# A change to a kernel

A Trainium2 kernel in raw Bass. Each change is traced through the code before it is run; then its result is given, and at the end why.

## The inputs

From the reference program:

~~~python
kernel_name = 'mk_adaln_ffn_d1_seqx_r8_3f3190'
~~~

The reference program's inputs, by name, type and shape:

~~~text
x: float32 [8, 256, 128]
cond_8: float32 [8, 8]
L0_cond_skill_gate: float32 [8, 128, 512]
L0_cond_skill_up: float32 [8, 128, 512]
L0_cond_skill_down: float32 [8, 512, 128]
L0_cond_shared_gate: float32 [128, 512]
L0_cond_shared_up: float32 [128, 512]
L0_cond_shared_down: float32 [512, 128]
L0_ffn_shared_w1: float32 [256, 128]
L0_ffn_shared_w2: float32 [128, 256]
L0_ffn_expert_w1: float32 [8, 256, 128]
L0_ffn_expert_w2: float32 [8, 128, 256]
L0_ffn_router_w: float32 [8, 128]
L0_ffn_ln_gamma: float32 [128]
L0_ffn_ln_beta: float32 [128]
~~~

## The kernel

This version passes the check below. Parts that the changes do not touch are left out, as marked.

~~~python
from contextlib import ExitStack
import concourse.bass as bass
from concourse import mybir
P = 128
ALU = mybir.AluOpType
ACT = mybir.ActivationFunctionType
F32 = mybir.dt.float32
F16 = mybir.dt.float16
U32 = mybir.dt.uint32
AX = mybir.AxisListType.X
WS = 256.0
LN_EPS = 1e-5
MIN_SCALE = 1e-5
def span(start, size):
    return slice(start, start + size) if isinstance(start, int) else bass.ds(start, size)
def moe_adaln_ffn(nc, x, cond, g_w, u_w, d_w, sg_w, su_w, sd_w, fs1, fs2, fe1, fe2, router, gamma, beta, out):
    B, S, D = x.shape
    E, _, I = g_w.shape
    NE, F, _ = fe1.shape
    assert (B, S, D, E, I, NE, F) == (8, 256, P, 8, 512, 8, 256)
    T = B * S
    BT = 2 * S
    NB = T // BT
    NT = BT // P
    NJ = S // P
    W = 3 * I
    SH = E
    NF = NE + 1
    FC = F // P
    K2 = 2
    F2_DVE = 8
    DOWN_LAG = 3
    SHQ = 2 * B
    NQ = SHQ + 4 * B
    PARTS = [(0, NT), (NT, NT), (2 * NT, NT), (3 * NT, NJ), (3 * NT + NJ, NJ)]
    TT = NB * NT
    X_PIECES = [(0, NJ), (NJ, NJ), (NT, NT), (2 * NT, NT), (3 * NT, NT)]
    X_BY_STEP = {0: 1, 2: 2, 4: 3, 8: 4, 12: 5}
    X_BESIDE = {0: 1, 2: 2, 5: 3, 9: 4}
    SPLIT_PARTS = [[] for _ in range(3)] + [[(k // 3, k % 3) for k in (2 * s, 2 * s + 1)] for s in range(12)] + [[]]
    STATISTICS_AT = [(1, 3), (2, 2), (3, 2)]
    NORM_AT = [(1, 6), (2, 4), (3, 4)]
    FEATURES_AT = [(2, 0), (2, 5), (3, 6)]
    LOGITS_AT = [(2, 1), (2, 6), (3, 7)]
    NG = 2
    G0 = [0, 2 * NT]
    GN = [2 * NT, NT + NJ]
    GP = [2, 4]
    GT = [n + NE - 1 for n in GN]
    DN = TT - NJ
    RUNS = [[3, 3, 2], [3, 3]]
    PIECES = [(0, 0, 3), (0, 3, 6), (0, 6, 8), (1, 8, 10), (1, 10, 12), (1, 12, 13), (1, 13, 14)]
    TILE_UNITS = [(0, 0, 4), (0, 4, 4), (0, 8, 4), (0, 12, 3), (1, 0, 4), (1, 4, 3), (1, 7, 3), (1, 10, 3)]
    assert all(sum(n for g, _, n in TILE_UNITS if g == h) == GT[h] for h in range(NG))
    UNITS = ([("shared", n) for n in range(3)] + [("tiles", j) for j in range(4)] + [("shared", 3)]
             + [("tiles", j) for j in range(4, 8)] + [("dense", d) for d in range(NE // 2)])
    TU = [UNITS.index(("tiles", j)) for j in range(len(TILE_UNITS))]
    LAST_SHARED = UNITS.index(("shared", NB - 1))
    SPLITS = [u for u, (kind, _) in enumerate(UNITS) if kind != "dense"]
    RING = [u for u in SPLITS if u != LAST_SHARED]
    sorted_dram = [nc.dram_tensor(f"sorted_scratch{g}", (GT[g] * P, D), F32, kind="Internal").ap() for g in range(NG)]
    routed_dram = [nc.dram_tensor(f"routed_scratch{g}", (GT[g] * P, D), F32, kind="Internal").ap() for g in range(NG)]
    with ExitStack() as ctx:
        def sb(name, shape, dt=F32):
            return ctx.enter_context(nc.sbuf_tensor(name, shape, dt))
        def sem(name):
            return ctx.enter_context(nc.semaphore(name))
        def group_units(g):
            return [j for j, (h, _, _) in enumerate(TILE_UNITS) if h == g]
# ... lines 70 to 72 left out
        earlier = sb("earlier", [P, P], F16)
# ... lines 74 to 91 left out
        SH_SLOT = 4
        SLOTS = [3, 1, 0, 2, SH_SLOT, 3, 1, 0]
# ... lines 94 to 97 left out
        at = NF * F + NF * F // 2
# ... lines 99 to 129 left out
        shared = sb("shared", [P, T])
# ... lines 131 to 138 left out
        h_all = sb("h_all", [P, T])
# ... lines 140 to 165 left out
        hsT = [sb(f"hsT{r}", [P, BT]) for r in range(2)]
        routed = sb("routed", [P, TT, D])
        def bank(name):
            return ctx.enter_context(nc.psum_tensor(name, [P, 512], F32))
# ... lines 170 to 175 left out
        ps_z = [ps_gate[0], ps_up[0]]
        ps_y = [ps_gate[1], ps_up[1]]
        ps_hT = ps_out
        x_in = [sem(f"x_in{n}") for n in range(len(X_PIECES))]
        shared_in = [sem(f"shared_in{n}") for n in range(3)]
        expert_in = [sem("expert_in_even"), sem("expert_in_odd")]
# ... lines 182 to 226 left out
        cleared = sem("cleared")
        scattered = [[sem(f"scattered{g}_{r}") for r in range(len(RUNS[g]))] for g in range(NG)]
        gathered = [sem(f"gathered{k}") for k in range(len(PIECES))]
        abs_done = sem("abs_done")
        thr_done = sem("thr_done")
        tstep = sem("tstep")
        tern_done = sem("tern_done")
        wq_dve = sem("wq_dve")
        wq_pool = sem("wq_pool")
        second_dve = sem("second_dve")
        second_pool = sem("second_pool")
        tern_in = [sem("tern_in_shared"), sem("tern_in_routed")]
        w2t_done = sem("w2t_done")
        w2_done = sem("w2_done")
        hs_in = [sem(f"hs_in{j}") for j in range(len(TILE_UNITS))]
        ht_done = sem("ht_done")
        ht_taken = sem("ht_taken")
        hx_hi = sem("hx_hi")
        hx_done = sem("hx_done")
        z_done = sem("z_done")
        silu_done = sem("silu_done")
        y_done = sem("y_done")
        y_taken = sem("y_taken")
        dense_step = sem("dense_step")
        gates_done = sem("gates_done")
        y_stored = [sem(f"y_stored{g}") for g in range(NG)]
        gate_tanh = sem("gate_tanh")
        gstep = sem("gstep")
        prob_done = sem("prob_done")
        out_ready = sem("out_ready")
        out_stored = sem("out_stored")
        block = ctx.enter_context(nc.Block())
        def w_cols(e, part, col):
            return span(e * (2 * W) + (part * W + col), P)
        def raw_cols(slot, part):
            return region[:, span(slot * W + part * I, I)]
        def raw_down(slot):
            return raw_cols(slot, 2).rearrange("p (c d) -> p c d", d=D)
        def w_hi(e, col, size):
            return span(e * (2 * W) + col, size)
        def w_lo(e, col, size):
            return span(e * (2 * W) + (W + col), size)
        def spread(ap, n):
            return ap.unsqueeze(2).broadcast_to([P, ap.shape[1], n])
        def over_rows(ap, n):
            return ap.unsqueeze(1).broadcast_to([P, n, ap.shape[1]])
        def part_cols(part):
            first, tiles = PARTS[part]
            return [(first + t, slice((first + t) % NT * P, ((first + t) % NT + 1) * P)) for t in range(tiles)]
        def c_tile(t):
            return c_sb[:, t % (2 * NT) * P:(t % (2 * NT) + 1) * P]
        def unit_rows(j):
            _, first, tiles = TILE_UNITS[j]
            return slice(first * P, (first + tiles) * P)
        def hx_of(u):
            return hx_last if u == LAST_SHARED or UNITS[u][0] == "dense" else hx16[RING.index(u) % 2]
        def split_no(u):
            return SPLITS.index(u if UNITS[u][0] != "dense" else LAST_SHARED)
        @block.sync
        def _(sp):
            def load_x(n):
                first, tiles = X_PIECES[n]
                b, nb = first // NJ, tiles // NJ
                sp.dma_start(x_tok[:, first * P:(first + tiles) * P].rearrange("p (b r) -> p b r", b=nb),
                             x[b:b + nb].rearrange("b (p j) d -> p b (j d)", j=NJ)).then_inc(x_in[n], 16)
            def load_expert(e):
                slot, done = SLOTS[e], expert_in[e % 2]
                if e >= 2:
                    sp.wait_ge(done, 48 * (e // 2))
                users = [at for at in range(e) if SLOTS[at] == slot]
                if users:
                    sp.wait_ge(wlo_done, users[-1] + 1)
                if slot == SH_SLOT:
                    sp.wait_ge(shared_split, 2)
                sp.dma_start(raw_cols(slot, 0), g_w[e]).then_inc(done, 16)
                sp.dma_start(raw_cols(slot, 1), u_w[e]).then_inc(done, 16)
                sp.dma_start(raw_down(slot), d_w[e].rearrange("(c p) d -> p c d", p=P)).then_inc(done, 16)
# ... lines 304 to 331 left out
            for f in range(NF):
                sp.wait_ge(tern_done, f + 1)
                for c in range(FC):
                    cols = slice(f * F + c * P, f * F + (c + 1) * P)
                    sp.dma_start(tern1T[:, cols], tern1[:, cols], transpose=True).then_inc(tern_in[f > 0], 16)
            def load_sorted(j):
                g, _, n = TILE_UNITS[j]
                for r, n_run in enumerate(RUNS[g]):
                    sp.wait_ge(scattered[g][r], 16 * n_run)
                sp.dma_start(hs_sb[j][:, 0:n, :],
                             sorted_dram[g][unit_rows(j)].rearrange("(i p) d -> p i d", p=P)).then_inc(hs_in[j], 16)
            def store_routed(j):
                g, _, n = TILE_UNITS[j]
                sp.wait_ge(y_taken, TU[j] + 1)
                sp.dma_start(routed_dram[g][unit_rows(j)].rearrange("(i p) d -> p i d", p=P),
                             y_sb[j][:, 0:n, :]).then_inc(y_stored[g], 16)
            for j in group_units(0):
                load_sorted(j)
            sp.wait_ge(out_taken, B)
            for j in group_units(1):
                load_sorted(j)
            for j in range(len(TILE_UNITS)):
                store_routed(j)
            def store(first, n, ready, count):
                sp.wait_ge(ready, count)
                sp.dma_start(out[first:first + n].rearrange("b (p j) d -> p b (j d)", j=NJ),
                             x_tok[:, first * S:(first + n) * S].rearrange("p (b r) -> p b r", b=n)
                             ).then_inc(out_stored, 16)
            store(0, 3, out_ready, 2)
            store(3, 1, out_ready, 3)
            store(4, 1, out_ready, 4)
            store(B - 1, 1, y_taken, len(UNITS))
            store(5, 1, out_ready, 5)
            store(6, 1, out_ready, 7)
            sp.wait_ge(out_stored, 16 * 6)
        @block.tensor
        def _(pe):
            def gate_up(Q, e):
                half, batch = Q % 2, Q // 2 if Q < SHQ else (Q - SHQ) // 4
                xs = slice(batch * S, (batch + 1) * S)
                for bank_, base, used, done in ((ps_gate[half], 0, gelu_done, gate_done),
                                                (ps_up[half], I, prod_done, gu_done)):
                    if Q >= 2:
                        pe.wait_ge(used, Q - 1)
                    if Q == 0:
                        pe.wait_ge(shared_split, 1 + base // I)
                    for m in range(2):
                        col = base + (2 * half + m) * P
                        dst = bank_[:, m * S:(m + 1) * S]
                        pe.matmul(dst, w16[:, w_cols(e, 0, col)], x16[:, 0, xs], start=True, stop=False)
                        pe.matmul(dst, w16[:, w_cols(e, 0, col)], x16[:, 1, xs], start=False, stop=False)
                        last = pe.matmul(dst, w16[:, w_cols(e, 1, col)], x16[:, 0, xs], start=False, stop=True)
                    last.then_inc(done, 1)
            def down_shared(Q):
                batch, first = Q // 2, Q % 2 == 0
                if first and batch >= 2:
                    pe.wait_ge(shared_taken, batch - 1)
                if Q == 0:
                    pe.wait_ge(shared_in[2], 32)
                pe.wait_ge(prod_done, Q + 1)
                for t in range(NJ):
                    for m in range(2):
                        last = pe.matmul(ps_out[batch % 2][:, t * P:(t + 1) * P],
                                         a32[:, Q % 4, m * S + t * P:m * S + (t + 1) * P],
                                         sd_32[Q % 2][:, m * P:(m + 1) * P], start=first and t == m == 0,
                                         stop=not first and t == m == 1)
                last.then_inc(down_done, 1)
            def down(Q, e):
                batch, first, final = (Q - SHQ) // 4, Q % 4 == 0, Q % 4 == 3
                if first:
                    if batch < 2:
                        pe.wait_ge(shared_taken, B + batch - 1)
                    else:
                        pe.wait_ge(out_taken, batch - 1)
                pe.wait_ge(alo_done, Q - SHQ + 1)
                for t in range(NJ):
                    dst = ps_out[batch % 2][:, t * P:(t + 1) * P]
                    for m in range(2):
                        col = 2 * I + (2 * (Q % 2) + m) * P
                        hi, lo = (a16[:, Q % 4, part, m * S + t * P:m * S + (t + 1) * P] for part in range(2))
                        pe.matmul(dst, hi, w16[:, w_cols(e, 0, col)], start=first and t == m == 0, stop=False)
                        pe.matmul(dst, hi, w16[:, w_cols(e, 1, col)], start=False, stop=False)
                        last = pe.matmul(dst, lo, w16[:, w_cols(e, 0, col)], start=False, stop=final and t == m == 1)
                last.then_inc(down_done, 1)
            def x_transpose(n):
                pe.wait_ge(x_in[n], 16)
                if n >= 2:
                    pe.wait_ge(xlo_done, n - 1)
                first, tiles = X_PIECES[n]
                for t in range(tiles):
                    last = pe.transpose(x_bank[n][:, t * P:(t + 1) * P],
                                        x_tok[:, (first + t) * P:(first + t + 1) * P], ident[:, :])
                last.then_inc(xt_done, 1)
            def to_features(part, bank_free, count):
                pe.wait_ge(norm_done, part + 1)
                pe.wait_ge(bank_free, count)
                for t, cols in part_cols(part):
                    last = pe.transpose(ps_b[:, cols], norm[:, t, :], ident[:, :])
                last.then_inc(t2_done, 1)
            def logits(part):
                at = PARTS[part][0] % NT * P
                pe.wait_ge(h_done, part + 1)
                for i, (t, _) in enumerate(part_cols(part)):
                    last = pe.matmul(ps_b[:, at + i * NE:at + (i + 1) * NE], h_all[:, t * P:(t + 1) * P],
                                     routerT[:, :], start=True, stop=True)
                last.then_inc(logits_done, 1)
            def second_weights(k, bank_, bank_free, count):
                pe.wait_ge(bank_free, count)
                for f in range(2 * k, min(2 * k + 2, NF)):
                    if f < F2_DVE:
                        pe.wait_ge(wq_dve, f + 1)
                    else:
                        pe.wait_ge(wq_pool, f - F2_DVE + 1)
                    for c in range(FC):
                        last = pe.transpose(bank_[:, (f % 2) * F + c * P:(f % 2) * F + (c + 1) * P],
                                            f2_raw[:, f * F + c * P:f * F + (c + 1) * P], ident[:, :])
                last.then_inc(w2t_done, 1)
            def ranks(g):
                pe.wait_ge(chosen_done, GP[g])
                wide = (GN[g] + 1) * NE
                picks = chosen_e[g][:, :, :].rearrange("p t e -> p (t e)")
                pe.matmul(ps_b[:, 0:wide], earlier[:, :], picks, start=True, stop=False)
                for s in range(1, GN[g] + 1):
                    last = pe.matmul(ps_b[:, s * NE:wide], ones[:, :], picks[:, 0:wide - s * NE], start=False,
                                     stop=s == GN[g])
                last.then_inc(rank_done, 1)
            def chosen(m):
                at = (m // 2) * 8 + m % 2
                return pe.value_load(top_i[0:1, at:at + 1], min_val=0, max_val=E - 1)
            def warm_up(n):
                for _ in range(n):
                    pe.matmul(ps_out[1][:, 0:2 * P], zeros16[:, 0:P], zeros16[:, :], start=True, stop=True)
# ... lines 464 to 482 left out
            for Q in range(SHQ, NQ):
                i, q = divmod(Q - SHQ, 8)
                gate_up(Q, experts[Q])
                if Q % 2 == 1 and Q < NQ - 1:
                    experts += [chosen((Q - SHQ) // 2 + 1)] * 2
                if (i, q) == (1, 2):
                    second_weights(0, ps_a, xlo_done, len(X_PIECES))
                if (i, q) == (2, 2):
                    second_weights(1, ps_a, w2_done, 1)
# ... lines 492 to 504 left out
                if Q - DOWN_LAG < SHQ:
                    down_shared(Q - DOWN_LAG)
                else:
                    down(Q - DOWN_LAG, experts[Q - DOWN_LAG])
            def sorted_T(j):
                n = TILE_UNITS[j][2]
                pe.wait_ge(hs_in[j], 16)
                if j >= 2:
                    pe.wait_ge(ht_taken, j - 1)
                else:
                    pe.wait_ge(out_taken, B - 1 + j)
                for t in range(n):
                    last = pe.transpose(ps_hT[j % 2][:, t * P:(t + 1) * P], hs_sb[j][:, t, :], ident[:, :])
                last.then_inc(ht_done, 1)
            tile_experts = {}
            def experts_of(g):
                pe.wait_ge(tiles_ready, g + 1)
                _, tile_experts[g] = nc.values_load_multi_w_load_instructions(
                    tile_e[g][0:1, :], engines=[mybir.EngineType.PE], min_val=1, max_val=NE, bass_reorder=False,
                    skip_runtime_bounds_check_because="tile_tables takes the minimum of a count and NE - 1, and adds 1")
            def tile_expert(j, t):
                g, first, _ = TILE_UNITS[j]
                return tile_experts[g][first + t]
            def first_layer(u):
                kind, at = UNITS[u]
                hx = hx_of(u)
                pe.wait_ge(hx_done, split_no(u) + 1)
                if kind == "shared":
                    pe.wait_ge(tern_in[0], 16 * FC)
                else:
                    pe.wait_ge(tern_in[1], 16 * FC * NE)
                for k in range(2):
                    if u == 0:
                        pe.wait_ge((gelu_done, prod_done)[k], NQ - 1)
                    else:
                        pe.wait_ge(silu_done, 2 * u + k - 1)
                    if kind == "shared":
                        for part in range(2):
                            last = pe.matmul(ps_z[k][:, :], tern1T[:, k * P:(k + 1) * P], hx[:, part, :],
                                             start=part == 0, stop=part == 1)
                    elif kind == "dense":
                        f = 2 * at + k + 1
                        for c in range(FC):
                            for part in range(2):
                                last = pe.matmul(ps_z[k][:, c * S:(c + 1) * S],
                                                 tern1T[:, f * F + c * P:f * F + (c + 1) * P], hx[:, part, S:2 * S],
                                                 start=part == 0, stop=part == 1)
                    else:
                        for t in range(2 * k, min(2 * k + 2, TILE_UNITS[at][2])):
                            for c in range(FC):
                                w = tern1T[:, bass.ds(tile_expert(at, t) * F + c * P, P)]
                                col = (t % 2) * F + c * P
                                for part in range(2):
                                    last = pe.matmul(ps_z[k][:, col:col + P], w, hx[:, part, t * P:(t + 1) * P],
                                                     start=part == 0, stop=part == 1)
                    last.then_inc(z_done, 1)
            def second_layer(u):
                kind, at = UNITS[u]
                pe.wait_ge(w2_done, 1 if kind == "shared" else 5)
                if u < 2:
                    pe.wait_ge((gelu_done, prod_done)[u], NQ)
                else:
                    pe.wait_ge(y_taken, u - 1)
                pe.wait_ge(silu_done, 2 * u + 2)
                for t in range(TILE_UNITS[at][2] if kind == "tiles" else NT):
                    for c in range(FC):
                        if kind == "shared":
                            s = s_sb[(2 * u + c) % 4][:, t * P:(t + 1) * P]
                            w = w2q[:, c * P:(c + 1) * P]
                        elif kind == "dense":
                            s = s_sb[(2 * u + t // NJ) % 4][:, c * S + t % NJ * P:c * S + (t % NJ + 1) * P]
                            f = 2 * at + t // NJ + 1
                            w = w2q[:, f * F + c * P:f * F + (c + 1) * P]
                        else:
                            col = (t % 2) * F + c * P
                            s = s_sb[(2 * u + t // 2) % 4][:, col:col + P]
                            w = w2q[:, bass.ds(tile_expert(at, t) * F + c * P, P)]
                        last = pe.matmul(ps_y[u % 2][:, t * P:(t + 1) * P], s, w, start=c == 0, stop=c == FC - 1)
                last.then_inc(y_done, 1)
            first_layer(0)
            down(NQ - 3, experts[NQ - 3])
            down(NQ - 2, experts[NQ - 2])
            first_layer(1)
            down(NQ - 1, experts[NQ - 1])
            to_features(3, ldif_done, 3)
            sorted_T(0)
            second_layer(0)
            logits(3)
            first_layer(2)
            sorted_T(1)
            ranks(1)
            second_layer(1)
            experts_of(0)
            for u in range(TU[0], len(UNITS)):
                if u == LAST_SHARED:
                    sorted_T(4)
                if u == TU[7] + 1:
                    second_layer(u - 1)
                first_layer(u)
                if u == LAST_SHARED:
                    experts_of(1)
                    sorted_T(5)
                elif u + 2 in TU[2:4] + TU[6:]:
                    sorted_T(TU.index(u + 2))
                if u == TU[1]:
                    to_features(4, slots_ready, 2)
                if u == TU[2]:
                    logits(4)
                if u != TU[7] + 1:
                    second_layer(u - 1)
            second_layer(len(UNITS) - 1)
        @block.scalar
        def _(act):
# ... lines 618 to 623 left out
            def shared_hi(part):
                act.wait_ge(shared_in[part], 16)
                act.activation(w16[:, w_hi(SH, part * I, I)], raw_cols(SH_SLOT, part), ACT.Copy,
                               scale=WS).then_inc(whi_done, 1)
            def x_hi(n):
                act.wait_ge(xt_done, n + 1)
                first, tiles = X_PIECES[n]
                act.activation(x16[:, 0, first * P:(first + tiles) * P], x_bank[n][:, 0:tiles * P],
                               ACT.Copy).then_inc(xhi_done, 1)
            def expert_hi(e, part):
                act.wait_ge(expert_in[e % 2], 48 * (e // 2 + 1))
                act.activation(w16[:, w_hi(e, part * I, I)], raw_cols(SLOTS[e], part), ACT.Copy,
                               scale=WS).then_inc(whi_done, 1)
            def gelu(Q):
                act.wait_ge(gate_done, Q + 1)
                if Q >= 2:
                    act.wait_ge(prod_done, Q - 1)
                act.activation(g_sb[:, Q % 2, :], ps_gate[Q % 2][:, :], ACT.Gelu_apprx_tanh,
                               scale=1.0 / WS).then_inc(gelu_done, 1)
            def act_part_hi(Q):
                act.wait_ge(prod_done, Q + 1)
                act.wait_ge(down_done, Q - 3)
                act.activation(a16[:, Q % 4, 0, :], a_sb[:, Q % 2, :], ACT.Copy).then_inc(ahi_done, 1)
# ... lines 647 to 649 left out
            def take_shared(b):
                act.wait_ge(down_done, 2 * b + 2)
                act.activation(shared[:, b * S:(b + 1) * S], ps_out[b % 2][:, 0:S], ACT.Copy,
                               scale=1.0 / WS).then_inc(shared_taken, 1)
            for Q in range(SHQ):
                gelu(Q)
                if Q % 2 == 1 and Q >= 5:
                    take_shared((Q - 5) // 2)
                if Q in X_BESIDE:
# ... lines 659 to 665 left out
            def abs_sums(f):
                if f >= 1:
                    act.wait_ge(abs_done, f)
                for c in range(FC):
                    act.activation(abs_junk[:, c * P:(c + 1) * P], f1_raw[:, (f * FC + c) * P:(f * FC + c + 1) * P],
                                   ACT.Abs, scale=1.0 / D, accum_out=sums[:, 3 * f + c:3 * f + c + 1])
                act.activation(abs_junk[:, F:2 * F], f2_raw[:, f * F:(f + 1) * F], ACT.Abs, scale=1.0 / F,
                               accum_out=sums[:, 3 * f + FC:3 * f + FC + 1]).then_inc(abs_done, 1)
            def second_weights(k, bank_):
                cols = slice(2 * k * F, min(2 * k + 2, NF) * F)
                act.wait_ge(w2t_done, k + 1)
                act.activation(w2q[:, cols], bank_[:, 0:cols.stop - cols.start], ACT.Copy).then_inc(w2_done, 1)
            def normalise(part):
                act.wait_ge(rstd_done, part + 1)
                for t, _ in part_cols(part):
                    last = act.activation(norm[:, t, :], c_tile(t), ACT.Identity,
                                          bias=shift[:, t % NT:t % NT + 1], scale=rstd[:, t % NT:t % NT + 1])
                last.then_inc(norm_done, 1)
            def features(part):
                first, tiles = PARTS[part]
                act.wait_ge(t2_done, part + 1)
                act.activation(h_all[:, first * P:(first + tiles) * P],
                               ps_b[:, first % NT * P:(first % NT + tiles) * P], ACT.Identity, bias=beta_sb[:, :],
                               scale=gamma_sb[:, :]).then_inc(h_done, 1)
# ... lines 690 to 721 left out
            def sorted_features(j):
                n = TILE_UNITS[j][2] * P
                act.wait_ge(ht_done, j + 1)
                if j >= 2:
                    act.wait_ge(hx_done, split_no(TU[j - 2]) + 1)
                act.activation(hsT[j % 2][:, 0:n], ps_hT[j % 2][:, 0:n], ACT.Identity, bias=beta_sb[:, :],
                               scale=gamma_sb[:, :]).then_inc(ht_taken, 1)
            def silu(u):
                kind, at = UNITS[u]
                if u >= 2:
                    act.wait_ge(y_done, u - 1)
                if kind == "tiles":
                    g, first, n = TILE_UNITS[at]
# ... lines 735 to 763 left out
            for u in range(TU[0], len(UNITS)):
# ... lines 765 to 767 left out
                if u == TU[5]:
                    act.wait_ge(ldif_done, len(PARTS))
                    act.activation(lth[:, :, :], ldif[:, :, :], ACT.Tanh, scale=0.5).then_inc(gate_tanh, 1)
                if u + 2 in TU[2:]:
                    sorted_features(TU.index(u + 2))
        @block.vector
        def _(dve):
            def weight_lo(e, slot, part):
                return dve.scalar_tensor_tensor(out=w16[:, w_lo(e, part * I, I)], in0=raw_cols(slot, part),
                                                scalar=WS, in1=w16[:, w_hi(e, part * I, I)],
                                                op0=ALU.mult, op1=ALU.subtract)
            def x_lo(n):
                dve.wait_ge(xhi_done, n + 1)
                first, tiles = X_PIECES[n]
                cols = slice(first * P, (first + tiles) * P)
                dve.tensor_tensor(x16[:, 1, cols], x_bank[n][:, 0:tiles * P], x16[:, 0, cols],
                                  ALU.subtract).then_inc(xlo_done, 1)
# ... lines 785 to 790 left out
            def choose_experts(b):
                dve.max(top_v[:, b, :], cond_sb[:, b, :]).then_inc(pick, 1)
                dve.wait_ge(pick, 2 * b + 1)
                dve.max_index(top_i[:, b * 8:(b + 1) * 8], top_v[:, b, :], cond_sb[:, b, :]).then_inc(pick, 1)
            def product(Q, weight):
                dst = a32[:, Q % 4, :] if Q < SHQ else a_sb[:, Q % 2, :]
                dve.wait_ge(gelu_done, Q + 1)
                dve.wait_ge(gu_done, Q + 1)
                if 4 <= Q < SHQ:
                    dve.wait_ge(down_done, Q - 3)
                if Q >= SHQ + 2:
                    dve.wait_ge(alo_done, Q - SHQ - 1)
                dve.scalar_tensor_tensor(out=dst, in0=g_sb[:, Q % 2, :], scalar=weight,
                                         in1=ps_up[Q % 2][:, :], op0=ALU.mult, op1=ALU.mult).then_inc(prod_done, 1)
            def act_part_lo(Q):
                dve.wait_ge(ahi_done, Q - SHQ + 1)
                dve.wait_ge(down_done, Q - 3)
                dve.tensor_tensor(a16[:, Q % 4, 1, :], a_sb[:, Q % 2, :], a16[:, Q % 4, 0, :],
                                  ALU.subtract).then_inc(alo_done, 1)
# ... lines 810 to 832 left out
            def take_batch(b):
                n = b // 2
                dve.wait_ge(down_done, SHQ + 4 * b + 4)
                if n >= 2:
                    dve.wait_ge(norm_done, n - 1)
                dve.scalar_tensor_tensor(out=c_sb[:, b % 4 * S:(b % 4 + 1) * S], in0=ps_out[b % 2][:, 0:S],
                                         scalar=1.0 / (WS * WS), in1=shared[:, b * S:(b + 1) * S],
                                         op0=ALU.mult, op1=ALU.add).then_inc(out_taken, 1)
            def statistics(part):
                first, tiles = PARTS[part]
                cols = slice(first % NT, first % NT + tiles)
                dve.wait_ge(out_taken, (first + tiles) // NJ)
                for t, _ in part_cols(part):
                    last = dve.bn_stats(stats[:, t % NT, :], c_tile(t))
                last.then_inc(stats_done, 1)
                dve.wait_ge(stats_done, 2 * part + 1)
                for t, _ in part_cols(part):
                    last = dve.bn_aggr(mean_var[:, t % NT, :], stats[:, t % NT, :])
                last.then_inc(stats_done, 1)
                dve.wait_ge(stats_done, 2 * part + 2)
                if part >= 1:
                    dve.wait_ge(rstd_done, min(part, 3))
                dve.tensor_scalar(var_e[:, cols], mean_var[:, cols, 1], LN_EPS, None, ALU.add)
                dve.tensor_scalar(neg_mean[:, cols], mean_var[:, cols, 0], -1.0, None, ALU.mult).then_inc(var_done, 1)
            def choose(part):
                first, n = PARTS[part]
                at = first % NT * P
                lg = ps_b[:, at:at + n * NE].rearrange("p (t e) -> p t e", e=NE)
                mine = ldif[:, first:first + n, :]
                if first >= DN:
                    picks = dense_e[:, :, :]
                else:
                    g = int(first >= G0[1])
                    picks = chosen_e[g][:, first - G0[g]:first - G0[g] + n, :]
                dve.wait_ge(logits_done, part + 1)
                dve.tensor_reduce(lmax[:, 0:n], lg, AX, ALU.max).then_inc(lmax_done, 1)
                dve.wait_ge(lmax_done, part + 1)
                dve.tensor_tensor(mine, lg, spread(lmax[:, 0:n], NE), ALU.subtract).then_inc(ldif_done, 1)
                dve.wait_ge(ldif_done, part + 1)
                dve.scalar_tensor_tensor(out=score[:, 0:n, :], in0=mine, scalar=0.0, in1=rank_desc[:, 0:n, :],
                                         op0=ALU.is_ge, op1=ALU.mult).then_inc(score_done, 1)
                dve.wait_ge(score_done, part + 1)
                dve.tensor_reduce(smax[:, 0:n], score[:, 0:n, :], AX, ALU.max).then_inc(smax_done, 1)
                dve.wait_ge(smax_done, part + 1)
                dve.tensor_tensor(picks, score[:, 0:n, :], spread(smax[:, 0:n], NE),
                                  ALU.is_equal).then_inc(chosen_done, 1)
            SS = 10
            def sort(g):
                n = GN[g]
                picks = chosen_e[g][:, 0:n, :]
                rank = ps_b[:, 0:n * NE].rearrange("p (t e) -> p t e", e=NE)
                count = ps_b[:, n * NE:(n + 1) * NE]
                dve.wait_ge(sort_const, 1)
                dve.wait_ge(rank_done, g + 1)
                dve.tensor_tensor(over[:, :, 0:n], spread(count, n), tile_start[:, :, 0:n],
                                  ALU.is_gt).then_inc(sstep, 1)
                dve.wait_ge(sstep, SS * g + 1)
                dve.tensor_reduce(n_tiles[:, :], over[:, :, 0:n], AX, ALU.add).then_inc(sstep, 1)
                dve.wait_ge(sstep, SS * g + 2)
                dve.tensor_tensor(n_below[:, :, :], over_rows(n_tiles[:, :], NE), below_e[:, :, :],
                                  ALU.mult).then_inc(sstep, 1)
                dve.wait_ge(sstep, SS * g + 3)
                dve.tensor_reduce(first_tile[:, :], n_below[:, :, :], AX, ALU.add).then_inc(sstep, 1)
                dve.wait_ge(sstep, SS * g + 4)
                dve.tensor_tensor(end_tile[:, :], first_tile[:, :], n_tiles[:, :], ALU.add)
                dve.scalar_tensor_tensor(out=place[:, 0:n, :], in0=over_rows(first_tile[:, :], n), scalar=float(P),
                                         in1=rank, op0=ALU.mult, op1=ALU.add).then_inc(sstep, 1)
                dve.wait_ge(sstep, SS * g + 5)
                dve.tensor_tensor(place[:, 0:n, :], place[:, 0:n, :], picks, ALU.mult).then_inc(sstep, 1)
                dve.wait_ge(sstep, SS * g + 6)
                dve.tensor_reduce(slot_f[:, 0:n], place[:, 0:n, :], AX, ALU.add).then_inc(sstep, 1)
                dve.wait_ge(sstep, SS * g + 7)
                dve.tensor_scalar(slot_u[g][:, :], slot_f[:, 0:n], 0.0, None, ALU.add).then_inc(slots_ready, 1)
            def tile_tables(g):
                tiles = GT[g]
                dve.tensor_tensor(past[:, 0:tiles, 1:NE + 1], tile_no[:, 0:tiles, :], over_rows(end_tile[:, :], tiles),
                                  ALU.is_ge).then_inc(sstep, 1)
                dve.wait_ge(sstep, SS * g + 8)
                dve.tensor_reduce(tile_f[:, 0:tiles], past[:, 0:tiles, 1:NE + 1], AX, ALU.add)
                dve.tensor_tensor(tile_is[:, 0:tiles, :], past[:, 0:tiles, 0:NE], past[:, 0:tiles, 1:NE + 1],
                                  ALU.subtract).then_inc(sstep, 1)
                dve.wait_ge(sstep, SS * g + 9)
                dve.tensor_scalar(tile_e[g][:, :], tile_f[:, 0:tiles], float(NE - 1), 1.0, ALU.min,
                                  ALU.add).then_inc(tiles_ready, 1)
                of_expert = scales[:, 3:3 * NF].rearrange("p (e k) -> p e k", k=3)
                dve.wait_ge(thr_done, NF)
                for c in range(FC):
                    last = dve.tensor_tensor(tile_sc[:, c, 0:tiles, :], tile_is[:, 0:tiles, :],
                                             over_rows(of_expert[:, :, c], tiles), ALU.mult)
                last.then_inc(sstep, 1)
                dve.wait_ge(sstep, SS * g + 10)
                for c in range(FC):
                    last = dve.tensor_reduce(tile_scale[g][:, c, :], tile_sc[:, c, 0:tiles, :], AX, ALU.add)
                last.then_inc(tile_scales, 1)
            def split(u):
                kind, at = UNITS[u]
                dst, no = hx_of(u), split_no(u)
                if kind == "shared":
                    n, src = BT, h_all[:, at * BT:(at + 1) * BT]
                    dve.wait_ge(h_done, len(PARTS) if u == LAST_SHARED else at + 1)
                else:
                    n = TILE_UNITS[at][2] * P
                    src = hsT[at % 2][:, 0:n]
                    dve.wait_ge(ht_taken, at + 1)
                if u in RING and RING.index(u) >= 2:
                    dve.wait_ge(z_done, 2 * RING[RING.index(u) - 2] + 2)
                dve.tensor_copy(dst[:, 0, 0:n], src).then_inc(hx_hi, 1)
                dve.wait_ge(hx_hi, no + 1)
                dve.tensor_tensor(dst[:, 1, 0:n], src, dst[:, 0, 0:n], ALU.subtract).then_inc(hx_done, 1)
            def add_shared(u):
                n = UNITS[u][1]
                mine = x_tok[:, n * BT:(n + 1) * BT]
                dve.wait_ge(y_done, u + 1)
                dve.tensor_tensor(mine, ps_y[u % 2][:, :], mine, ALU.add).then_inc(y_taken, 1)
            def take_routed(u):
                j = UNITS[u][1]
                n = TILE_UNITS[j][2]
                dve.wait_ge(y_done, u + 1)
                dve.tensor_copy(y_sb[j][:, 0:n, :].rearrange("p i d -> p (i d)"),
                                ps_y[u % 2][:, 0:n * P]).then_inc(y_taken, 1)
            def add_dense(u):
                d = UNITS[u][1]
                dve.wait_ge(gates_done, 1)
                dve.wait_ge(y_done, u + 1)
                dve.wait_ge(y_taken, u)
                for k in range(2):
                    for t in range(NJ):
                        mine = x_tok[:, (DN + t) * P:(DN + t + 1) * P]
                        y = ps_y[u % 2][:, (k * NJ + t) * P:(k * NJ + t + 1) * P]
                        last = dve.scalar_tensor_tensor(out=mine, in0=y, scalar=gate[:, t, 2 * d + k:2 * d + k + 1],
                                                        in1=mine, op0=ALU.mult, op1=ALU.add)
                    if k == 0:
                        last.then_inc(dense_step, 1)
                        dve.wait_ge(dense_step, d + 1)
                last.then_inc(y_taken, 1)
            def round_second(f):
                two = slice(3 * f + FC, 3 * f + 3)
                f2 = f2_raw[:, f * F:(f + 1) * F]
                dve.wait_ge(thr_done, f + 1)
                for sign, (dst, op) in enumerate(((above2, ALU.is_gt), (below2, ALU.is_lt))):
                    last = dve.tensor_scalar(dst[:, :], f2, halves[:, sign, two], scales[:, two], op, ALU.mult)
                last.then_inc(second_dve, 1)
                dve.wait_ge(second_dve, f + 1)
                dve.tensor_tensor(f2, above2[:, :], below2[:, :], ALU.subtract).then_inc(wq_dve, 1)
                dve.wait_ge(wq_dve, f + 1)
            seconds = [(0, 3), (0, 5), (0, 7), (1, 1), (1, 4), (1, 7), (2, 3), (2, 5)]
            dve.wait_ge(pick, 2 * B + 2)
            for Q in range(SHQ, NQ):
# ... lines 981 to 983 left out
                if Q > SHQ:
                    act_part_lo(Q - 1)
                if i >= 1 and q == 2:
                    take_batch(2 * i - 1)
                if (i, q) == (3, 5):
                    split(1)
                if (i, q) in STATISTICS_AT:
                    statistics(STATISTICS_AT.index((i, q)))
# ... lines 992 to 995 left out
                if (i, q) == (2, 4):
                    split(0)
                if (i, q) == (3, 0):
                    sort(0)
                if q == 6:
                    take_batch(2 * i)
                if (i, q) == (3, 6):
                    statistics(3)
                if (i, q) in seconds:
                    round_second(seconds.index((i, q)))
            def take(u):
                kind, _ = UNITS[u]
                if kind == "tiles":
                    take_routed(u)
                elif kind == "shared":
                    add_shared(u)
                else:
                    add_dense(u)
            act_part_lo(NQ - 1)
            choose(2)
            split(2)
            take_batch(B - 1)
            statistics(4)
            split(TU[0])
            choose(3)
            take(0)
            sort(1)
            split(TU[1])
            take(1)
            take(2)
            def routing():
                dve.wait_ge(gate_tanh, 1)
                dve.tensor_scalar(lden[:, :, :], lth[:, :, :], -1.0, 1.0, ALU.mult, ALU.add).then_inc(gstep, 1)
                dve.wait_ge(gstep, 1)
                dve.reciprocal(lden[:, :, :], lden[:, :, :]).then_inc(gstep, 1)
                dve.wait_ge(gstep, 2)
                dve.scalar_tensor_tensor(out=lex[:, :, :], in0=lth[:, :, :], scalar=1.0, in1=lden[:, :, :],
                                         op0=ALU.add, op1=ALU.mult).then_inc(gstep, 1)
                dve.wait_ge(gstep, 3)
                dve.tensor_reduce(lsum[:, :], lex[:, :, :], AX, ALU.add).then_inc(gstep, 1)
                dve.wait_ge(gstep, 4)
                dve.reciprocal(prob[:, :], lsum[:, :]).then_inc(prob_done, 1)
                dve.wait_ge(prob_done, 1)
                dve.wait_ge(chosen_done, len(PARTS))
                dve.tensor_tensor(gate[:, :, :], dense_e[:, :, :], spread(prob[:, DN:TT], NE),
                                  ALU.mult).then_inc(gates_done, 1)
            def finish(k):
                _, first, last_tile = PIECES[k]
                dve.wait_ge(gathered[k], 16 * (last_tile - first))
                for t in range(first, last_tile):
                    mine = x_tok[:, t * P:(t + 1) * P]
                    last = dve.scalar_tensor_tensor(out=mine, in0=routed[:, t, :], scalar=prob[:, t:t + 1], in1=mine,
                                                    op0=ALU.mult, op1=ALU.add)
                last.then_inc(out_ready, 1)
            for u in range(TU[0], len(UNITS)):
                kind, at = UNITS[u]
                if u + 2 in SPLITS:
                    split(u + 2)
                if u == TU[1]:
                    tile_tables(1)
                if u == TU[4]:
                    choose(4)
                if u == TU[6]:
                    routing()
                take(u)
                if kind == "dense" and at == 0:
                    finish(0)
                    finish(1)
                elif kind == "dense" and at < 3:
                    finish(at + 1)
            for k in range(4, len(PIECES)):
                finish(k)
        @block.gpsimd
        def _(pool):
            pool.memset(zeros[:, :], 0.0).then_inc(zeros_done, 1)
            pool.memset(ident[:, :], 0.0).then_inc(const_step, 1)
            pool.wait_ge(const_step, 1)
            pool.affine_select(out=ident[:, :], in_=ident[:, :], compare_op=ALU.not_equal, fill=1.0, base=0,
                               pattern=[[-1, P]], channel_multiplier=1).then_inc(const_step, 1)
            pool.wait_ge(const_step, 2)
            for e in range(NE):
                pool.memset(rank_desc[:, :, e], float(NE - e))
            pool.memset(neg_half[:, :], -0.5).then_inc(const_step, 1)
            pool.wait_ge(const_step, 3)
            pool.memset(ones[:, :], 1.0).then_inc(const_done, 1)
            pool.memset(below_e[:, :, :], 1.0).then_inc(const_step, 1)
            for g in range(NG):
                pool.memset(chosen_e[g][:, :, :], 0.0)
            pool.memset(past[:, :, :], 1.0)
# ... lines 1085 to 1094 left out
            pool.wait_ge(expert_in[0], 48)
            pool.tensor_scalar(w16[:, w_hi(0, 0, W)], region[:, SLOTS[0] * W:(SLOTS[0] + 1) * W], WS, None,
                               ALU.mult).then_inc(e0_hi, 1)
            def round_first(f):
                all3 = slice(3 * f, 3 * f + 3)
                pool.wait_ge(abs_done, f + 1)
                pool.tensor_scalar(scales[:, all3], sums[:, all3], MIN_SCALE, None, ALU.max).then_inc(tstep, 1)
                pool.wait_ge(tstep, 2 * f + 1)
                for sign in range(2):
                    last = pool.tensor_scalar(halves[:, sign, all3], scales[:, all3], 0.5 - sign, None, ALU.mult)
                last.then_inc(thr_done, 1)
                pool.wait_ge(thr_done, f + 1)
                for sign, (dst, op) in enumerate(((above1, ALU.is_gt), (below1, ALU.is_lt))):
                    for c in range(FC):
                        cols = slice(f * F + c * P, f * F + (c + 1) * P)
                        last = pool.tensor_scalar(dst[:, c * P:(c + 1) * P], f1_raw[:, cols],
                                                  halves[:, sign, 3 * f + c:3 * f + c + 1], None, op)
                last.then_inc(tstep, 1)
                pool.wait_ge(tstep, 2 * f + 2)
# ... lines 1114 to 1116 left out
            def round_second(f):
                two = slice(3 * f + FC, 3 * f + 3)
                f2 = f2_raw[:, f * F:(f + 1) * F]
                for sign, (dst, op) in enumerate(((above2p, ALU.is_gt), (below2p, ALU.is_lt))):
                    last = pool.tensor_scalar(dst[:, :], f2, halves[:, sign, two], scales[:, two], op, ALU.mult)
                last.then_inc(second_pool, 1)
                pool.wait_ge(second_pool, f - F2_DVE + 1)
                pool.tensor_tensor(f2, above2p[:, :], below2p[:, :], ALU.subtract).then_inc(wq_pool, 1)
                pool.wait_ge(wq_pool, f - F2_DVE + 1)
            def deviation(part):
                first, tiles = PARTS[part]
                cols = slice(first % NT, first % NT + tiles)
                pool.wait_ge(var_done, part + 1)
                if part >= 1:
                    pool.wait_ge(norm_done, min(part, 3))
                pool.tensor_tensor(rstd[:, cols], var_e[:, cols], neg_half[:, cols], ALU.pow).then_inc(pow_done, 1)
                pool.wait_ge(pow_done, part + 1)
                pool.tensor_tensor(shift[:, cols], neg_mean[:, cols], rstd[:, cols], ALU.mult).then_inc(rstd_done, 1)
            def scatter(g, r):
                for t in range(sum(RUNS[g][:r]), sum(RUNS[g][:r + 1])):
                    pool.indirect_dma_start(out=sorted_dram[g],
                                            out_offset=bass.IndirectOffsetOnAxis(ap=slot_u[g][:, t:t + 1], axis=0),
                                            in_=norm[:, G0[g] + t, :], in_offset=None).then_inc(scattered[g][r], 16)
            def gather(k):
                g, first, last_tile = PIECES[k]
                pool.wait_ge(y_stored[g], 16 * len(group_units(g)))
                for t in range(first, last_tile):
                    at = t - G0[g]
                    pool.indirect_dma_start(out=routed[:, t, :], out_offset=None, in_=routed_dram[g],
                                            in_offset=bass.IndirectOffsetOnAxis(ap=slot_u[g][:, at:at + 1], axis=0)
                                            ).then_inc(gathered[k], 16)
# ... lines 1148 to 1170 left out
_INS = ["x", "cond_8", "L0_cond_skill_gate", "L0_cond_skill_up", "L0_cond_skill_down", "L0_cond_shared_gate",
        "L0_cond_shared_up", "L0_cond_shared_down", "L0_ffn_shared_w1", "L0_ffn_shared_w2", "L0_ffn_expert_w1",
        "L0_ffn_expert_w2", "L0_ffn_router_w", "L0_ffn_ln_gamma", "L0_ffn_ln_beta"]
def kernel(**inputs):
# ... lines 1175 to 1179 left out
    for name in _INS:
        a = np.ascontiguousarray(inputs[name])
        arrays[f"in_{name}"] = a
        args.append(nc.dram_tensor(f"in_{name}", a.shape, mybir.dt.from_np(a.dtype), kind="ExternalInput").ap())
    out = nc.dram_tensor("out", arrays["in_x"].shape, F32, kind="ExternalOutput").ap()
# ... lines 1185 to 1188 left out
~~~

## The check

Each version is built for the chip and then run in the instruction-level simulator with its race detector on. The run must end, and the outputs must be finite and agree with the reference within bounds. A version can fail by a data race, a semaphore race, a deadlock, NaN or inf, wrong values, a read of memory that it has not written, or a refusal by the build. The simulator fills memory that was never written with NaN and refuses most reads of bytes that still belong to an earlier tile.

## Change 1, to the kernel above

~~~diff
--- before.py
+++ after.py
@@ -246,6 +246,7 @@
         z_done = sem("z_done")
         silu_done = sem("silu_done")
         y_done = sem("y_done")
+        y_half = sem("y_half")
         y_taken = sem("y_taken")
         dense_step = sem("dense_step")
         gates_done = sem("gates_done")
@@ -360,8 +361,8 @@
             store(0, 3, out_ready, 2)
             store(3, 1, out_ready, 3)
             store(4, 1, out_ready, 4)
+            store(5, 1, out_ready, 5)
             store(B - 1, 1, y_taken, len(UNITS))
-            store(5, 1, out_ready, 5)
             store(6, 1, out_ready, 7)
             sp.wait_ge(out_stored, 16 * 6)
         @block.tensor
@@ -558,15 +559,16 @@
                                     last = pe.matmul(ps_z[k][:, col:col + P], w, hx[:, part, t * P:(t + 1) * P],
                                                      start=part == 0, stop=part == 1)
                     last.then_inc(z_done, 1)
-            def second_layer(u):
+            def second_layer(u, tiles=None):
                 kind, at = UNITS[u]
+                n = TILE_UNITS[at][2] if kind == "tiles" else NT
                 pe.wait_ge(w2_done, 1 if kind == "shared" else 5)
                 if u < 2:
                     pe.wait_ge((gelu_done, prod_done)[u], NQ)
                 else:
                     pe.wait_ge(y_taken, u - 1)
                 pe.wait_ge(silu_done, 2 * u + 2)
-                for t in range(TILE_UNITS[at][2] if kind == "tiles" else NT):
+                for t in tiles or range(n):
                     for c in range(FC):
                         if kind == "shared":
                             s = s_sb[(2 * u + c) % 4][:, t * P:(t + 1) * P]
@@ -580,7 +582,10 @@
                             s = s_sb[(2 * u + t // 2) % 4][:, col:col + P]
                             w = w2q[:, bass.ds(tile_expert(at, t) * F + c * P, P)]
                         last = pe.matmul(ps_y[u % 2][:, t * P:(t + 1) * P], s, w, start=c == 0, stop=c == FC - 1)
-                last.then_inc(y_done, 1)
+                    if kind == "dense" and t == NJ - 1:
+                        last.then_inc(y_half, 1)
+                    if t == n - 1:
+                        last.then_inc(y_done, 1)
             first_layer(0)
             down(NQ - 3, experts[NQ - 3])
             down(NQ - 2, experts[NQ - 2])
@@ -588,11 +593,12 @@
             down(NQ - 1, experts[NQ - 1])
             to_features(3, ldif_done, 3)
             sorted_T(0)
-            second_layer(0)
+            second_layer(0, range(NJ))
             logits(3)
-            first_layer(2)
+            second_layer(0, range(NJ, NT))
             sorted_T(1)
             ranks(1)
+            first_layer(2)
             second_layer(1)
             experts_of(0)
             for u in range(TU[0], len(UNITS)):
@@ -924,21 +930,30 @@
                 for c in range(FC):
                     last = dve.tensor_reduce(tile_scale[g][:, c, :], tile_sc[:, c, 0:tiles, :], AX, ALU.add)
                 last.then_inc(tile_scales, 1)
-            def split(u):
+            def split_source(u):
                 kind, at = UNITS[u]
-                dst, no = hx_of(u), split_no(u)
                 if kind == "shared":
-                    n, src = BT, h_all[:, at * BT:(at + 1) * BT]
+                    return BT, h_all[:, at * BT:(at + 1) * BT]
+                n = TILE_UNITS[at][2] * P
+                return n, hsT[at % 2][:, 0:n]
+            def split_high(u):
+                kind, at = UNITS[u]
+                n, src = split_source(u)
+                if kind == "shared":
                     dve.wait_ge(h_done, len(PARTS) if u == LAST_SHARED else at + 1)
                 else:
-                    n = TILE_UNITS[at][2] * P
-                    src = hsT[at % 2][:, 0:n]
                     dve.wait_ge(ht_taken, at + 1)
                 if u in RING and RING.index(u) >= 2:
                     dve.wait_ge(z_done, 2 * RING[RING.index(u) - 2] + 2)
-                dve.tensor_copy(dst[:, 0, 0:n], src).then_inc(hx_hi, 1)
-                dve.wait_ge(hx_hi, no + 1)
+                dve.tensor_copy(hx_of(u)[:, 0, 0:n], src).then_inc(hx_hi, 1)
+            def split_low(u):
+                n, src = split_source(u)
+                dst = hx_of(u)
+                dve.wait_ge(hx_hi, split_no(u) + 1)
                 dve.tensor_tensor(dst[:, 1, 0:n], src, dst[:, 0, 0:n], ALU.subtract).then_inc(hx_done, 1)
+            def split(u):
+                split_high(u)
+                split_low(u)
             def add_shared(u):
                 n = UNITS[u][1]
                 mine = x_tok[:, n * BT:(n + 1) * BT]
@@ -953,9 +968,12 @@
             def add_dense(u):
                 d = UNITS[u][1]
                 dve.wait_ge(gates_done, 1)
-                dve.wait_ge(y_done, u + 1)
                 dve.wait_ge(y_taken, u)
                 for k in range(2):
+                    if k == 0:
+                        dve.wait_ge(y_half, d + 1)
+                    else:
+                        dve.wait_ge(y_done, u + 1)
                     for t in range(NJ):
                         mine = x_tok[:, (DN + t) * P:(DN + t + 1) * P]
                         y = ps_y[u % 2][:, (k * NJ + t) * P:(k * NJ + t + 1) * P]
@@ -1016,10 +1034,11 @@
             split(2)
             take_batch(B - 1)
             statistics(4)
-            split(TU[0])
             choose(3)
+            split_high(TU[0])
+            sort(1)
+            split_low(TU[0])
             take(0)
-            sort(1)
             split(TU[1])
             take(1)
             take(2)
@@ -1061,9 +1080,12 @@
                 if kind == "dense" and at == 0:
                     finish(0)
                     finish(1)
-                elif kind == "dense" and at < 3:
-                    finish(at + 1)
-            for k in range(4, len(PIECES)):
+                if kind == "dense" and at == 1:
+                    finish(2)
+                    finish(3)
+                if kind == "dense" and at == 2:
+                    finish(4)
+            for k in range(5, len(PIECES)):
                 finish(k)
         @block.gpsimd
         def _(pool):
~~~

### Trace

1. Hunks in order.
- New semaphore `y_half`.
- SP: `store(5, 1, out_ready, 5)` moves ahead of `store(B - 1, 1, y_taken, len(UNITS))`.
- PE `second_layer` takes a `tiles` range, increments `y_half` at `t == NJ - 1` for dense units and `y_done` at `t == n - 1`. It touches `ps_y[u % 2]`, `s_sb`, `w2q`.
- PE order: `second_layer(0)` is cut in two around `logits(3)`; `first_layer(2)` moves behind `ranks(1)`. Touches `ps_y[0]`, `ps_b`, `ps_z`.
- DVE `split` is cut into `split_high` (`hx_hi`) and `split_low` (`hx_done`).
- DVE `add_dense`: the `y_done` wait moves to k = 1; k = 0 waits on `y_half`. Touches `ps_y[u % 2]`, `x_tok`, `gate`.
- DVE order: `choose(3)`, `split_high(TU[0])`, `sort(1)`, `split_low(TU[0])`, `take(0)`.
- DVE: `finish(2..4)` move earlier (`gathered`, `out_ready`).

2. Constants. NJ = 2, NT = 4, DN = 14, FC = 2. UNITS: 0-2 shared, 3-6 tiles, 7 shared, 8-11 tiles, 12-15 dense; TU = [3,4,5,6,8,9,10,11]; SPLITS = 0..11; RING = SPLITS without 7. `ps_y = [ps_gate[1], ps_up[1]]`, each `[P, 512]` F32, 2 KiB per partition, one bank.

3. `y_done` count. For shared and dense units n = 4, so the increment sits on the last matmul of t = 3. In `second_layer(0, range(NJ))` t is 0, 1 and nothing fires; in `range(NJ, NT)` t = 3 fires. For tile units n = 3 or 4 and t = n - 1 fires. Each unit still gives one increment, 16 in all. `range(2)` is non-empty, so `tiles or range(n)` picks it. `y_half` fires at t = 1 of u = 12..15, values 1..4, matching `d + 1` for d = 0..3. No matmul carries both increments, since NJ - 1 = 1 and n - 1 = 3.

4. Split `second_layer(0)`. Does `logits(3)` break an accumulation group? Groups are per t (`start=c == 0, stop=c == FC - 1`) and close before the cut; `logits(3)` writes `ps_b`, not `ps_y[0]`. The second call repeats waits already met (`gelu_done` >= NQ, `silu_done` >= 2). `add_shared(0)` reads the whole bank after `dve.wait_ge(y_done, 1)`, which the t = 3 matmul gives.

5. `add_dense`, first trip u = 12, d = 0, bank `ps_y[0]`. PE issues t = 0 (cols 0:128), t = 1 (128:256, then `y_half` = 1), t = 2 (256:384), t = 3 (384:512, then `y_done` = 13). DVE at k = 0 passes `dve.wait_ge(y_half, d + 1)` and reads `ps_y[0][:, 0:128]` and `[:, 128:256]`. Is anything holding the four matmuls of t = 2, 3 until those reads end, or the reads until t = 3 ends? PE's waits in `second_layer` (`w2_done`, `y_taken`, `silu_done`) all stand before the loop; nothing stands between t = 1 and t = 2. DVE's other waits before k = 0 are `gates_done` >= 1 and `y_taken` >= 12, the latter from DVE's own `take_routed(11)`; neither depends on t = 3 of unit 12. The `y_done` wait now comes only at k = 1. So DVE reads and PE writes of one bank, all 128 partitions, are unordered.

6. Do disjoint columns save it? The Trainium skill, "PSUM — Partial Sum Buffer", states that two engines on the same bank and quadrant at once raise a collision error whether they touch the same bytes or disjoint columns, and that PSUM must be guarded by bank and quadrant, not by address. The matmul output `ps_y[..][:, t * P:(t + 1) * P]` and the DVE input both span all four quadrants. This is a PSUM bank conflict. It repeats for u = 13 (`ps_y[1]`, `y_half` 2), u = 14, and the last trip u = 15 (`ps_y[1]`, `y_half` 4, `y_done` 16).

7. Could an earlier DVE instruction order it by chance? Before `take(12)` DVE ran `take(11)` (`y_done` >= 12 only). Before `take(13)`: `finish(0)`, `finish(1)` wait on `gathered`, from `y_stored[0]`, from `y_taken` <= 7. Before `take(14)`: `finish(2)`, `finish(3)`; `gathered[3]` follows `y_stored[1]` at 64, which follows `y_taken` >= 12. None reaches `y_done` >= u + 1. The conflict stands on each dense unit.

8. New PE/DVE order, deadlock? DVE `choose(3)` needs `logits_done` 4; `logits(3)` needs `h_done` 4 from `features(3)` after `to_features(3)`, plus the first half of `second_layer(0)` ahead of it, as before. `split_high(3)` needs `ht_taken` 1 (`sorted_T(0)`, earlier on PE) and `z_done` >= 2·RING[1] + 2 = 4 (`first_layer(1)`, earlier). `ranks(1)` needs `chosen_done` 4 from `choose(3)`; ahead of it `sorted_T(1)` needs `out_taken` 8 from `take_batch(7)`, earlier on DVE. `sort(1)` then gets `rank_done` 2. `first_layer(2)` needs `hx_done` 3 from `split(2)` and `silu_done` 3, 4 of unit 1. The printed waits form no cycle. ACT's order around `silu(0..2)`, `features(3)` and `sorted_features(0..1)` is left out.

9. `split_high`/`split_low`. `hx_hi` reaches 4 at `split_high(3)`; `sort(1)` touches neither semaphore; `split_low(3)` waits `hx_hi` >= `split_no(3) + 1` = 4. `hsT[0]` is rewritten by `sorted_features(2)` only after `hx_done` >= 4, given by `split_low(3)`. `hx_of(3)` = `hx16[1]`, last read by `first_layer(1)`, covered by `z_done` >= 4.

10. `ps_b` reuse. `ranks(1)` writes it after `chosen_done` 4, which ends `choose(3)`'s reads; `to_features(4, slots_ready, 2)` waits for `sort(1)`. `take(0)` now follows `sort(1)`; its `y_taken` 1 feeds `second_layer(2)`, later than `ranks(1)` on PE, so it is reachable.

11. `finish` and stores. `out_ready` order remains 0..6. `finish(3)` at u = 13 and `finish(4)` at u = 14 need `gathered[3]`, `gathered[4]`, which depend on `y_taken` >= 12, already passed; the Pool order of `gather` is left out. `store(5, ..)` needs `out_ready` 5 = `finish(4)`, tiles 10-11, batch 5, matching; those tiles got `add_shared(2)` earlier on DVE. SP's `store_routed` calls all precede the stores, so no gather waits behind a blocked store. Six stores still give 96.

12. Weighing. Counts, the reorder and the stores close on printed lines. The one fault is step 5: DVE's k = 0 reads of `ps_y[u % 2]` after `y_half` are unordered against PE's t = 2, 3 writes into the same bank, first at u = 12. The missing order holds on every schedule, so the run is expected to stop with a data race on that PSUM bank.

Verdict before the run: it fails with a data race (chance of passing: 12 in 100).

### Result

The version failed with a data race.

~~~text
PsumBankConflict: PSUM bank conflict (core 0): DVE READ(ps_gate1) and the earlier PE WRITE(ps_gate1) both use PSUM bank 1, partitions 0-31, and nothing orders them: the earlier instruction is PE instruction #1393 and engine DVE is only synchronized with PE instructions through #1389.
Prior Instruction I-5083 :  PE Matmult out=[dt.float32@ps_gate1_set+384:[[512, 128], [1, 128]]] in=[dt.float32@region_set+640:[[7680, 128], [1, 128]], dt.float32@region_set+5376:[[7680, 128], [1, 128]]] start_tensor_calc=False stop_tensor_calc=True tile_size=(128, 128) tile_position=(0, 0)  update:S[y_done]++1
Current Instruction I-6412 : DVE TensorScalarPtr wait:S[y_half]>=1 out=[dt.float32@x_tok_set+1792:[[2048, 128], [1, 128]]] in=[dt.float32@ps_gate1_set:[[512, 128], [1, 128]], dt.float32@gate_set:[[16, 128], [1, 1]], dt.float32@x_tok_set+1792:[[2048, 128], [1, 128]]] op0=AluOpType.mult reverse0=False op1=AluOpType.add reverse1=False apply_transpose=False is_tensor_scalar_addr=False is_scalar_tensor_tensor=True is_tensor_tensor_scan=False negate_second_output=False 
~~~

## Trying a fix

Step 5 found it: PE #1393, the `y_done` matmul at `ps_gate1` offset 384, shares bank 1 with DVE's `y_half` read, ordered only through #1389. A repair must hold PE's second half until `dense_step` reports those reads complete; this keeps the early k = 0 additions.

~~~diff
--- before.py
+++ after.py
@@ -570,4 +570,6 @@
                 pe.wait_ge(silu_done, 2 * u + 2)
                 for t in tiles or range(n):
+                    if kind == "dense" and t == NJ:
+                        pe.wait_ge(dense_step, at + 1)
                     for c in range(FC):
                         if kind == "shared":
~~~

PE now writes t = 2, 3 only after DVE's k = 0 additions, on all four dense units; `dense_step` reaches 1 to 4, matching `at + 1`. The k = 0 additions need `y_half`, `gates_done` and `y_taken`, none from the held matmuls, so no printed cycle appears. Later `dense_step` increments follow the next unit's `y_half`, after the PE wait. The remaining risk is a second fault in the reordered PE, DVE or left-out ACT work. Chance of passing: 88 in 100.

The patched version passed the check.

The pass confirms that waiting on `dense_step` orders the halves of each dense unit in the simulator; the patched version was not run on a chip. The patch cures the conflict and keeps the early k = 0 additions. It gives up PE's overlap with them, and PE now also waits behind `gates_done` and the `finish` calls ahead of `take(13)` to `take(15)`. Restoring the old `y_done` wait would also order the accesses, but would take back the early start; so the hold is one repair and not the only one, and the "must" before the run was too strong.

## Why change 1 failed

The rule comes from the Trainium skill, "PSUM — Partial Sum Buffer": two engines must be ordered per bank and quadrant, even on disjoint columns. Before the change, `dve.wait_ge(y_done, u + 1)` ahead of the `k` loop put DVE's reads behind the unit's last matmul. By that page a chip would be harmed whenever the accesses overlap in time, with a collision error and mostly wrong reads (not run).

The trace in hindsight. Step 5 decided the case, and step 6 supplied the bank rule. One item of step 1 is false: `finish(2)` does not move, since it follows `take(13)` (`at == 1`) both before and after the change; only `finish(3)` and `finish(4)` move earlier. It did not bear on the verdict.

Steps 8 and 11 rested partly on left-out lines: ACT's order around `silu`, `features(3)` and `sorted_features`, and the Pool order of `gather`. So step 12 is wrong to say that the reorder and the stores close on printed lines. The message bears out step 7 for the first dense unit; the other three are not named in it. The patched version keeps the PE and DVE reorder, the split halves and the store order, so the doubts of steps 8 and 11 closed in the simulator.

To carry over. When a consumer's wait is moved to an earlier, partial semaphore on a PSUM result, check whether the matmuls still to come write the same bank and quadrant as the early reads. Disjoint columns do not separate them; another bank or quadrant, the full wait, or a wait that holds those matmuls until the reads are done does.
